# A change to a kernel

A Trainium2 kernel in raw Bass. Each change is traced through the code before it is run; then its result is given, and at the end why.

## The inputs

From the reference program:

~~~python
kernel_name = 'mk_hybrid_d1_jaxref_r8_30f164'
~~~

The reference program's inputs, by name, type and shape:

~~~text
L0_attn_a_x: float32 [8, 256, 128]
L0_attn_a_Qw: float32 [128, 128]
L0_attn_a_Kw: float32 [128, 128]
L0_attn_a_Vw: float32 [128, 128]
L0_attn_b_W_DQ: float32 [64, 8]
L0_attn_b_W_UQ: float32 [8, 64]
L0_attn_b_W_DKV: float32 [128, 8]
L0_attn_b_W_UKV: float32 [16, 128]
L0_attn_b_W_QR: float32 [64, 8]
L0_attn_b_W_KR: float32 [64, 8]
L0_attn_b_W_O: float32 [8, 8]
L0_attn_b_q_norm_w: float32 [8]
L0_attn_b_k_norm_w: float32 [8]
L0_ffn_ln1_g: float32 [128]
L0_ffn_ln1_b: float32 [128]
L0_ffn_ln2_g: float32 [128]
L0_ffn_ln2_b: float32 [128]
L0_ffn_wq: float32 [128, 128]
L0_ffn_bq: float32 [128]
L0_ffn_wk: float32 [128, 128]
L0_ffn_bk: float32 [128]
L0_ffn_wv: float32 [128, 128]
L0_ffn_bv: float32 [128]
L0_ffn_wo: float32 [128, 128]
L0_ffn_bo: float32 [128]
L0_ffn_gate_w: float32 [128, 8]
L0_ffn_gate_b: float32 [8]
L0_ffn_w1: float32 [8, 128, 512]
L0_ffn_b1: float32 [8, 512]
L0_ffn_w2: float32 [8, 512, 128]
L0_ffn_b2: float32 [8, 128]
~~~

## The kernel

This version passes the check below. Parts that the changes do not touch are left out, as marked.

~~~python
from contextlib import ExitStack
import concourse.bass as bass
from concourse import mybir
F32 = mybir.dt.float32
BF16 = mybir.dt.bfloat16
I32 = mybir.dt.int32
ALU = mybir.AluOpType
ACT = mybir.ActivationFunctionType
AX_X = mybir.AxisListType.X
P = 128
B, S = 8, 256
T = B * S
NT = T // P
CH = 512
NC = T // CH
H, DH = 16, 8
E, F = 8, 512
FC = F // P
NR = NT + E - 1
ROWS = 9 * DH
AUG = ROWS + 2
ROW = P + 1
SLOTS = 3
SLOT = H * S
LN_EPS = 1e-5
RMS_EPS = 1.1920929e-07
NEG = -1e30
HEAD_SCALE = DH ** -0.5
PB = P * S
QPARTS = 5
def at_least(eng, sem, count):
    if isinstance(count, int) and count <= 0:
        return
    eng.wait_ge(sem, count)
def hybrid_block_kernel(nc, a, out):
    ctx = ExitStack()
    with ctx:
        ctx.enter_context(nc.allow_non_contiguous_dma("small weights are laid out on load"))
        def sb(name, shape, dt=F32):
            return ctx.enter_context(nc.sbuf_tensor(name, shape, dt))
        def sems(prefix, names):
            each = {n: ctx.enter_context(nc.semaphore(prefix + "_" + n)) for n in names.split()}
            return each
        q_parts = nc.dram_tensor("q_parts", (B, QPARTS, P * S), BF16, kind="Internal")
        k_parts = nc.dram_tensor("k_parts", (B, 3, P * S), BF16, kind="Internal")
        routed_x = [nc.dram_tensor(f"routed_x{i}", (NR * P, ROW), F32, kind="Internal") for i in range(2)]
        moe_out = nc.dram_tensor("moe_out", (T + NR * P, P), F32, kind="Internal")
        X = sb("X", [P, T])
        HAT = sb("HAT", [P, NT * ROW])
        U = sb("U", [P, T])
        V = sb("V", [P, T])
        XT = sb("XT", [P, T])
        QP = sb("QP", [P, 3 * T], BF16)
        KP = sb("KP", [P, 3 * T], BF16)
        QS = sb("QS", [P, SLOTS * SLOT], BF16)
        KS = sb("KS", [P, SLOTS * SLOT], BF16)
        VP = sb("VP", [P, 2 * H * 32])
        PR = sb("PR", [P, 8 * CH])
        OT = sb("OT", [P, S])
        RC = sb("RC", [P, S])
        RES = sb("RES", [P, 2 * CH])
        MN = sb("MN", [P, 2 * 2 * 8])
        MHI = sb("MHI", [8, 2 * S], BF16)
        MLO = sb("MLO", [8, 2 * S], BF16)
# ... lines 65 to 69 left out
        WN = RES[:, 0:2 * P]
        WQ, WK, WV, WO = (sb(n, [P, P]) for n in ("WQ", "WK", "WV", "WO"))
        GW = sb("GW", [P, E])
        GBR = sb("GBR", [P, E])
        BVR = sb("BVR", [P, P])
        BOR = sb("BOR", [P, P])
        COLS = sb("COLS", [P, 8])
        BQ, BK, G1, BE1, G2, BE2, QNW, KNW = (COLS[:, i:i + 1] for i in range(8))
        EPS = sb("EPS", [P, 2])
        TABLE = sb("TABLE", [P, 1])
        BDQK = sb("BDQK", [P, 2 * P])
        BDQ, BDK = BDQK[:, 0:P], BDQK[:, P:2 * P]
        BDG, BDV, BDO = (sb(n, [P, P]) for n in ("BDG", "BDV", "BDO"))
        SMALL = sb("SMALL", [P, 64])
        IDF = sb("IDF", [P, P])
        IDB = sb("IDB", [P, P], BF16)
        MSK = sb("MSK", [P, 2 * P], BF16)
        MSKT = sb("MSKT", [P, P], BF16)
        TRI = sb("TRI", [P, P], BF16)
        ONB = sb("ONB", [P, P], BF16)
        SELN = [sb(f"SELN{g}", [P, P]) for g in range(2)]
        SELD = [sb(f"SELD{g}", [P, P]) for g in range(2)]
        BLK = sb("BLK", [P, P])
        BLKP = sb("BLKP", [P, P])
        REV = sb("REV", [P, E])
        J128 = sb("J128", [P, NT])
        I24 = sb("I24", [P, NR])
        ST = sb("ST", [P, NT * 6])
        tok = {n: sb("t_" + n, [P, NT]) for n in ("a", "b", "mean", "var", "std", "rstd", "c", "rt", "nm", "rs")}
        R = {n: RES[:, i * P:(i + 1) * P] for i, n in enumerate(("lg", "eq", "hot", "cnt", "s0", "s1", "slot"))}
        HOTB = sb("HOTB", [P, NT * E], BF16)
        RT_ = {n: sb("r_" + n, [P, E]) for n in ("n", "m0", "m1", "base")}
        TOP = sb("TOP", [P, NT])
        SLF = sb("SLF", [P, NT])
        SLOTI = sb("SLOTI", [P, NT], I32)
        CMP = RC[:, 0:NR * E]
        EXF = sb("EXF", [P, NR])
        EXI = sb("EXI", [P, NR], I32)
        IDS = sb("IDS", [P, NR], I32)
        bank = [ctx.enter_context(nc.psum_tensor(f"bank{i}", [P, CH], F32)) for i in range(8)]
        QT = QS[:, 0:2 * T].bitcast(F32)
        KT = QS[:, 2 * T:4 * T].bitcast(F32)
        PA = PR[:, 0:2 * S]
        PT = PR[:, 2 * S:4 * S]
        SQ, TOK = ([PR[:, o + i * CH:o + (i + 1) * CH] for i in range(2)] for o in (0, 2 * CH))
        MS, SD, INV = ([PR[:, 4 * CH + o + i * 64:4 * CH + o + (i + 1) * 64] for i in range(2)] for o in (0, P, 2 * P))
        KW, KK = PR[:, 5 * CH:6 * CH], PR[:, 6 * CH:7 * CH]
        TWS = V
        XS = [PR[:, i * ROW:(i + 1) * ROW] for i in range(4)]
        XST, YS, W1S, MIDT = ([PR[:, 4 * ROW + o + i * w:4 * ROW + o + (i + 1) * w] for i in range(n)]
                              for o, w, n in ((0, P, 2), (2 * P, P, 4), (6 * P, F, 2), (14 * P, F, 2)))
        FILL = QP[:, 0:2 * NR * ROW].bitcast(F32)
        GATH = XT
        RAW = [RES[:, g * S:(g + 1) * S] for g in range(2)]
# ... lines 124 to 139 left out
        FFN, ATTN_B = "ffn", "attention b"
        LAYERS = (FFN, ATTN_B, FFN)
        EARLY = 12
        s_out = ctx.enter_context(nc.semaphore("s_out"))
        counts = {"dve": 0, "act": 0}
        def dve_then(dve, ins):
            counts["dve"] += 1
            ins.then_inc(step["dve"], 1)
            dve.wait_ge(step["dve"], counts["dve"])
        def phase_end(eng, own, k):
            eng.drain().then_inc(own, 1)
            for other in (ph["pe"], ph["act"], ph["dve"], ph["pool"], ph["sp"]):
                if other is not own:
                    eng.wait_ge(other, k)
        def clear(eng, phase):
            for sem in phase.values():
                eng.sem_clear(sem)
        def tile_(buf, t, n=1):
            return buf[:, t * P:(t + n) * P]
        def hat_(t):
            return HAT[:, t * ROW:t * ROW + P]
        def stats(dve, src, t):
            return dve.bn_stats(ST[:, 6 * t:6 * t + 6], tile_(src, t))
        def part(buf, c, i):
            return buf[:, 6 * c * S:6 * (c + 1) * S].rearrange("p (b i s) -> p b i s", i=3, s=S)[:, :, i, :]
        def halves(x):
            return x.rearrange("p (b s) -> p b s", s=S)
        def ln_dve(dve, s, src, twice, first=0):
            for t in range(first, NT):
                last = stats(dve, src, t)
            if first < NT:
                dve_then(dve, last)
            st = ST[:, :].rearrange("p (t k) -> p t k", k=6)
            me, ve, mo, vo = (st[:, :, i] for i in (1, 2, 4, 5))
            ta, tb, mean, var = (tok[n][:, :] for n in ("a", "b", "mean", "var"))
            dve.tensor_tensor(ta, me, mo, ALU.subtract)
            dve.tensor_tensor(tb, ve, vo, ALU.add)
            dve_then(dve, dve.tensor_tensor(mean, me, mo, ALU.add))
            dve.tensor_scalar(mean, mean, 0.5, None, ALU.mult)
            dve_then(dve, dve.tensor_tensor(ta, ta, ta, ALU.mult))
            dve_then(dve, dve.scalar_tensor_tensor(out=var, in0=ta, scalar=float(P // 4), in1=tb,
                                                   op0=ALU.mult, op1=ALU.add))
            dve.tensor_scalar(var, var, 1.0 / P, None, ALU.mult).then_inc(s["var"], 1)
            dve.wait_ge(s["std"], 1)
            rstd = tok["rstd"][:, :]
            dve_then(dve, dve.reciprocal(rstd, tok["std"][:, :]))
            scale = rstd
            if twice:
                dve_then(dve, dve.tensor_tensor(ta, var, rstd, ALU.mult))
                dve.tensor_tensor(ta, ta, rstd, ALU.mult).then_inc(s["var2"], 1)
                dve.wait_ge(s["std2"], 1)
                dve_then(dve, dve.reciprocal(tb, tok["c"][:, :]))
                scale = tok["rt"][:, :]
                dve_then(dve, dve.tensor_tensor(scale, tb, rstd, ALU.mult))
            for t in range(NT):
                dve.tensor_scalar(hat_(t), tile_(src, t), mean[:, t:t + 1], scale[:, t:t + 1],
                                  ALU.subtract, ALU.mult).then_inc(s["hat"], 1)
        def ln_act(act, s, twice):
            act.activation(TABLE[:, :], EPS[:, 0:1], ACT.Sqrt)
            act.wait_ge(s["var"], 1)
            act.activation(tok["std"][:, :], tok["var"][:, :], ACT.Sqrt, bias=EPS[:, 0:1]).then_inc(s["std"], 1)
            if twice:
                act.wait_ge(s["var2"], 1)
                act.activation(tok["c"][:, :], tok["a"][:, :], ACT.Sqrt, bias=EPS[:, 0:1]).then_inc(s["std2"], 1)
        def transpose_pe(pe, s):
            for c in range(NC):
                pe.wait_ge(s["hat"], 4 * c + 4)
                for i in range(4):
                    last = pe.transpose(bank[c][:, i * P:(i + 1) * P], hat_(4 * c + i), IDF[:, :])
                last.then_inc(s["xt_ps"], 1)
        def transpose_act(act, s, gain=None, bias=None):
            for c in range(NC):
                act.wait_ge(s["xt_ps"], c + 1)
                dst = XT[:, c * CH:(c + 1) * CH]
                if gain is None:
                    act.activation(dst, bank[c][:, :], ACT.Copy).then_inc(s["xt"], 1)
                else:
                    act.activation(dst, bank[c][:, :], ACT.Identity, scale=gain, bias=bias).then_inc(s["xt"], 1)
        def attn_a_pe(pe):
            s = pa
            transpose_pe(pe, s)
            for c in range(NC):
# ... lines 222 to 230 left out
                for i in range(4):
                    last = pe.matmul(bank[c][:, i * P:(i + 1) * P], tile_(XT, 4 * c + i), wa["Vw"][:, :],
                                     start=True, stop=True)
                last.then_inc(s["v_ps"], 1)
            pe.wait_ge(s["q_ev"], NC)
            pe.wait_ge(s["k_ev"], NC)
            pe.wait_ge(s["v_ev"], NC)
            for step_ in range(NT + 2):
                t = step_
# ... lines 240 to 262 left out
        def attn_a_act(act):
# ... lines 264 to 267 left out
            for c in range(NC):
                act.wait_ge(s["q_ps"], c + 1)
                act.activation(QT[:, c * CH:(c + 1) * CH], bank[4 + c % 2][:, :], ACT.Copy).then_inc(s["q_ev"], 1)
                act.wait_ge(s["v_ps"], c + 1)
                act.activation(V[:, c * CH:(c + 1) * CH], bank[c][:, :], ACT.Copy).then_inc(s["v_ev"], 1)
            act.activation(TABLE[:, :], EPS[:, 0:1], ACT.Exp)
            for t in range(NT + 1):
# ... lines 275 to 287 left out
        def attn_a_dve(dve):
# ... lines 289 to 294 left out
            for step_ in range(NT + 2):
                t = step_
                if t < NT:
# ... lines 298 to 301 left out
                    dve.tensor_scalar(tok["nm"][:, t:t + 1], tok["a"][:, t:t + 1], -(float(P) ** -0.5), None,
                                      ALU.mult).then_inc(s["maxed"], 1)
                t = step_ - 2
                if 0 <= t < NT:
                    dve_then(dve, dve.reciprocal(tok["b"][:, t:t + 1], tok["rs"][:, t:t + 1]))
                    dve.wait_ge(s["o_ps"], t + 1)
                    dve.scalar_tensor_tensor(out=tile_(X, t), in0=bank[4 + t % 2][:, 0:P], scalar=tok["b"][:, t:t + 1],
                                             in1=tile_(X, t), op0=ALU.mult, op1=ALU.add).then_inc(s["done"], 1)
                    if t:
                        dve.wait_ge(s["done"], t)
                        stats(dve, X, t - 1)
        def slot_of(b):
            return (b % SLOTS) * SLOT
        def core_pe(pe, s, causal, wout):
# ... lines 316 to 348 left out
            def maxima(b, u):
                pe.wait_ge(s["maxed"], 16 * b + 8 * u + 8)
                at_least(pe, s["m_lo"], 2 * b + u)
                for qt in range(2):
                    last = pe.transpose(bank[5][0:8, u * S + qt * P:u * S + (qt + 1) * P],
                                        MN[:, u * 16 + qt * 8:u * 16 + qt * 8 + 8], IDF[:, :])
                last.then_inc(s["m_t"], 1)
# ... lines 356 to 372 left out
            def select(b, k):
                g = k % 2
                if k == 0:
                    pe.wait_ge(s["raw0"], b + 1)
                    at_least(pe, s["added"], b)
                if k == 1:
                    pe.wait_ge(s["raw1"], b + 1)
                o = (1 - k // 2) * S
                last = pe.matmul(bank[6][:, o:o + S], (SELD, SELN)[k // 2][g][:, :], RAW[g],
                                 start=(g == 0), stop=(g == 1))
                if k == 3:
                    last.then_inc(s["selected"], 1)
            def project(b):
                pe.wait_ge(s["normed"], b + 1)
                for i in range(2):
                    last = pe.matmul(bank[6][:, i * P:(i + 1) * P], OT[:, i * P:(i + 1) * P], wout[:, :],
                                     start=True, stop=True)
                last.then_inc(s["projected"], 1)
            def batch(b, now, before, last_):
                for n in range(H):
# ... lines 393 to 409 left out
                    if n == 14 and last_:
                        project(b - 2)
            pe.wait_ge(s_pre["q_done"], 2 * NC)
            pe.wait_ge(s_pre["v_ev"], NC)
            batch(0, True, False, False)
            batch(1, True, True, False)
# ... lines 416 to 419 left out
        def core_act(act, s, causal):
            def exps(b, n):
                act.wait_ge(s["st"], 16 * b + n + 1)
                if n % 4 == 0:
                    at_least(act, s["pv"], 4 * b + n // 4 - 1)
                w = CH - P if causal else CH
                act.activation(PR[:, (n % 8) * CH:(n % 8) * CH + w], bank[2 + n % 2][:, 0:w], ACT.Exp,
                               scale=HEAD_SCALE).then_inc(s["exped"], 1)
            def high(b, u):
                act.wait_ge(s["m_t"], 2 * b + u + 1)
                at_least(act, s["shift1"] if u else s["shift0"], 32 * b)
                act.activation(MHI[:, u * S:(u + 1) * S], bank[5][0:8, u * S:(u + 1) * S], ACT.Copy)\
                    .then_inc(s["m_hi"], 1)
            def raw(b, g):
                act.wait_ge(s["pv"], 4 * b + 2 * g + 2)
                at_least(act, s["selected"], b)
                act.activation(RAW[g], bank[7 if g else 4][:, 0:S], ACT.Copy).then_inc(s["raw1" if g else "raw0"], 1)
            def batch(b, now, before, last_):
                for n in range(H):
                    if before:
                        exps(b - 1, n)
                    if n == 2 and before:
                        high(b - 1, 1)
                    if n == 4 and last_:
                        raw(b - 2, 1)
                    if n == 10 and now:
                        high(b, 0)
                    if n == 13 and before:
                        raw(b - 1, 0)
            act.activation(TABLE[:, :], EPS[:, 0:1], ACT.Exp)
# ... lines 450 to 455 left out
        def core_dve(dve, s, acc):
            def maximum(b, n):
                dve.wait_ge(s["scored"], 16 * b + n + 1)
                if n % 8 == 0:
                    at_least(dve, s["m_t"], 2 * b - 1 + n // 8)
                u = n // 8
                o = MN[:, u * 16:(u + 1) * 16].rearrange("p (t n) -> p t n", n=8)[:, :, n % 8]
                dve.tensor_reduce(out=o, in_=bank[n % 2][:, :].rearrange("p (t k) -> p t k", k=S), axis=AX_X,
                                  op=ALU.max, negate=True).then_inc(s["maxed"], 1)
            def low(b, u):
                dve.wait_ge(s["m_hi"], 2 * b + u + 1)
                at_least(dve, s["shift1"] if u else s["shift0"], 32 * b)
                dve.tensor_tensor(MLO[:, u * S:(u + 1) * S], bank[5][0:8, u * S:(u + 1) * S],
                                  MHI[:, u * S:(u + 1) * S], ALU.subtract).then_inc(s["m_lo"], 1)
            def invert(b, i):
                dve.wait_ge(s["selected"], b + 1)
                dve.reciprocal(RC[:, i * P:(i + 1) * P], bank[6][:, S + i * P:S + (i + 1) * P]).then_inc(s["inverted"], 1)
            def divide(b):
                dve.wait_ge(s["inverted"], 2 * b + 2)
                at_least(dve, s["projected"], b)
                dve.tensor_tensor(OT[:, :], bank[6][:, 0:S], RC[:, :], ALU.mult).then_inc(s["normed"], 1)
            def add(b):
                dve.wait_ge(s["projected"], b + 1)
                d = acc[:, bass.ds(b * S, S)]
                dve.tensor_tensor(d, d, bank[6][:, 0:S], ALU.add).then_inc(s["added"], 1)
            def batch(b, now, before, last_):
                for n in range(H):
                    if now:
                        maximum(b, n)
                    if n == 3 and before:
                        low(b - 1, 1)
                    if n == 4 and not now and before:
                        dve.wait_ge(s["added"], EARLY // 2)
                        for t in range(EARLY):
                            stats(dve, acc, t)
                    if n in (9, 10) and last_:
                        invert(b - 2, n - 9)
                    if n == 11 and now:
                        low(b, 0)
                    if n == 12 and last_:
                        divide(b - 2)
                    if n == 15 and last_:
                        add(b - 2)
            batch(0, True, False, False)
            batch(1, True, True, False)
# ... lines 501 to 506 left out
        def core_pool(pool, s, inner):
            def pad(b):
                src = V[:, bass.ds(b * S, S)].rearrange("p (k j r d) -> p k j r d", k=2, j=4, r=4)
                dst = VP[:, :].rearrange("p (k j r c) -> p k j r c", k=2, j=4, r=4)
                for r in range(4):
                    at_least(pool, s["pv"], 4 * b - 3 + r)
                    o = 16 * (r % 2)
                    pool.tensor_copy(dst[:, :, :, r, o:o + DH], src[:, :, :, r, :]).then_inc(s["v_padded"], 1)
            pool.wait_ge(s_pre["v_ev"], NC)
            pad(0)
            if inner:
# ... lines 518 to 520 left out
        def core_sp(sp, s, parts):
            def store_parts(c):
                sp.wait_ge(s_pre["q_done"], 2 * (c + 1))
                sp.dma_start(bass.AP(k_parts, 6 * c * PB, [[S, P], [PB, 6], [1, S]]),
                             KP[:, 6 * c * S:6 * (c + 1) * S].rearrange("p (x s) -> p x s", s=S)).then_inc(parts[c], 16)
                for b in (2 * c, 2 * c + 1):
                    for first, n in ((0, 3), (3, 2)):
                        sp.dma_start(bass.AP(q_parts, (QPARTS * b + first) * PB, [[S, P], [PB, n], [1, S]]),
                                     QP[:, 3 * b * S:(3 * b + n) * S].rearrange("p (i s) -> p i s", s=S))\
                            .then_inc(parts[c], 16)
            def load(b):
                sp.wait_ge(parts[b // 2], 80)
                at_least(sp, s["st"], 16 * (b - SLOTS + 1))
                sem, o = (s["qk_in0"], s["qk_in1"])[b % 2], slot_of(b)
                for i in range(3):
                    rows = slice(3 * DH * i, 3 * DH * (i + 1))
                    sp.dma_start(QS[rows, o:o + SLOT],
                                 bass.AP(q_parts, (QPARTS * b + i) * PB, [[SLOT, 3 * DH], [1, SLOT]])).then_inc(sem, 16)
                    sp.dma_start(KS[rows, o:o + SLOT],
                                 bass.AP(k_parts, 3 * b * PB, [[SLOT, 3 * DH], [1, SLOT]])).then_inc(sem, 16)
            def ready(b):
                sp.wait_ge((s["qk_in0"], s["qk_in1"])[b % 2], 96 * (b // 2 + 1))
                sp.sem_inc(s["qk_ready"], 1)
            def shift(b, u):
                sp.wait_ge(s["m_lo"], 2 * b + u + 1)
                o = slot_of(b) + u * 8 * S
                for row, m in ((ROWS, MHI), (ROWS + 1, MLO)):
                    sp.dma_start(QS[row:row + 1, o:o + 8 * S].rearrange("o (n t) -> o n t", t=S),
                                 m[:, u * S:(u + 1) * S]).then_inc(s["shift1"] if u else s["shift0"], 16)
            for c in range(NC):
                store_parts(c)
                if c == 1:
                    load(0)
                if c == 2:
                    load(1)
            ready(0)
            for b in range(B + 1):
                if 1 <= b < B - 1:
                    load(b + 1)
                if b >= 1:
                    shift(b - 1, 1)
                if b < B:
                    shift(b, 0)
                if b + 1 < B:
                    ready(b + 1)
        def second_parts(act, s, c):
            for i, buf in enumerate((QP, KP)):
                act.wait_ge(s["r2"], 2 * c + i + 1)
                act.activation(part(buf, c, 1), halves(RES[:, i * CH:(i + 1) * CH]), ACT.Copy).then_inc(s["ka"], 1)
        def third_parts(pool, s):
            for c in range(NC):
                for i, buf in enumerate((QP, KP)):
                    pool.wait_ge(s["ka"], 2 * c + i + 1)
                    pool.tensor_tensor(part(buf, c, 2), halves(RES[:, i * CH:(i + 1) * CH]), part(buf, c, 1),
                                       ALU.subtract).then_inc(s["q_done"], 1)
        def ffn_pre_pe(pe, s):
            transpose_pe(pe, s)
            for c in range(NC):
                pe.wait_ge(s["xt"], c + 1)
                xc = XT[:, c * CH:(c + 1) * CH]
                at_least(pe, s["r2"], 2 * (c - 1))
                pe.matmul(bank[4 + c % 2][:, :], WQ[:, :], xc, start=True, stop=True).then_inc(s["q_ps"], 1)
                pe.matmul(bank[6 + c % 2][:, :], WK[:, :], xc, start=True, stop=True).then_inc(s["k_ps"], 1)
                for i in range(4):
                    last = pe.matmul(bank[c][:, i * P:(i + 1) * P], tile_(XT, 4 * c + i), WV[:, :],
                                     start=True, stop=True)
                last.then_inc(s["v_ps"], 1)
        def ffn_pre_act(act, s):
            ln_act(act, s, True)
            transpose_act(act, s, G1, BE1)
            for c in range(NC):
                for i, (sem, bk, bias, buf) in enumerate(((s["q_ps"], 4, BQ, QP), (s["k_ps"], 6, BK, KP))):
                    act.wait_ge(sem, c + 1)
                    act.activation(part(buf, c, 0), halves(bank[bk + c % 2][:, :]), ACT.Identity, bias=bias)\
                        .then_inc(s["qa"], 1)
                second_parts(act, s, c)
        def ffn_pre_dve(dve, s, first):
            ln_dve(dve, s, X, True, first)
            for c in range(NC):
                for i, (bk, bias, buf) in enumerate(((4, BQ, QP), (6, BK, KP))):
                    dve.wait_ge(s["qa"], 2 * c + i + 1)
                    at_least(dve, s["q_done"], 2 * (c - 1) + i + 1)
                    dve.scalar_tensor_tensor(out=halves(RES[:, i * CH:(i + 1) * CH]), in0=halves(bank[bk + c % 2][:, :]),
                                             scalar=bias, in1=part(buf, c, 0), op0=ALU.add, op1=ALU.subtract)\
                        .then_inc(s["r2"], 1)
                dve.wait_ge(s["v_ps"], c + 1)
                dve.tensor_tensor(V[:, c * CH:(c + 1) * CH].rearrange("p (t n) -> p t n", n=P),
                                  bank[c][:, :].rearrange("p (t n) -> p t n", n=P),
                                  BVR[:, :].rearrange("p (o n) -> p o n", o=1).to_broadcast([P, 4, P]), ALU.add)\
                    .then_inc(s["v_ev"], 1)
        def inner_residual(pool, s):
            for t in range(NT):
                pool.wait_ge(s["hat"], t + 1)
                pool.tensor_scalar(tile_(U, t), hat_(t), tok["c"][:, t:t + 1], None, ALU.mult)\
                    .then_inc(s["u0"], 1)
            pool.wait_ge(s["u0"], NT)
            u = U[:, :].rearrange("p (t n) -> p t n", n=P)
            pool.tensor_tensor(u, u, BOR[:, :].rearrange("p (o n) -> p o n", o=1).to_broadcast([P, NT, P]), ALU.add)\
                .then_inc(s["u0"], 1)
        def expert_reg(eng, i):
            return eng.value_load(EXI[0:1, i:i + 1], min_val=0, max_val=E - 1)
        def ffn_post_pe(pe, s, first_layer):
            v = dict(hat=s["v_hat"], xt_ps=s["v_xt_ps"])
            transpose_pe(pe, v)
            for t in range(NT):
                if t % 4 == 0:
# ... lines 627 to 661 left out
        def ffn_post_act(act, s):
            ln_act(act, dict(var=s["v_var"], std=s["v_std"]), False)
            transpose_act(act, dict(xt_ps=s["v_xt_ps"], xt=s["v_xt"]), G2, BE2)
            for k in range(NR + 1):
                i = k
                if i < NR:
                    act.wait_ge(s["x_t"], i + 1)
                    at_least(act, s["up"], i - 1)
                    act.activation(XST[i % 2], bank[i % 2][:, 0:P], ACT.Identity, scale=G2, bias=BE2).then_inc(s["x_tb"], 1)
                i = k - 1
                if i >= 0:
                    act.wait_ge(s["mid"], i + 1)
                    act.activation(MIDT[i % 2], MIDT[i % 2], ACT.Relu).then_inc(s["relu"], 1)
        def ffn_post_dve(dve, s, rows, first_layer, last_layer):
            ln_dve(dve, dict(var=s["v_var"], std=s["v_std"], hat=s["v_hat"]), U, False, EARLY)
            dve.wait_ge(s["logits"], 1)
            def te(buf):
                return buf.rearrange("p (t e) -> p t e", e=E)
            def over_t(row):
                return row.rearrange("p (o e) -> p o e", o=1).to_broadcast([P, NT, E])
            def over_e(col):
                return col.rearrange("p (t o) -> p t o", o=1).to_broadcast([P, NT, E])
            lg, eq, hot, cnt, s0, s1, sl = (te(R[n]) for n in ("lg", "eq", "hot", "cnt", "s0", "s1", "slot"))
            dve_then(dve, dve.tensor_tensor(lg, te(bank[4][:, 0:P]), over_t(GBR[:, :]), ALU.add))
            dve_then(dve, dve.tensor_reduce(out=TOP[:, :], in_=lg, axis=AX_X, op=ALU.max))
            dve_then(dve, dve.tensor_tensor(eq, lg, over_e(TOP[:, :]), ALU.is_equal))
            dve_then(dve, dve.tensor_tensor(eq, eq, over_t(REV[:, :]), ALU.mult))
            dve_then(dve, dve.tensor_reduce(out=TOP[:, :], in_=eq, axis=AX_X, op=ALU.max))
            dve_then(dve, dve.tensor_tensor(hot, over_e(TOP[:, :]), over_t(REV[:, :]), ALU.is_equal))
# ... lines 691 to 694 left out
            for d in (1, 2, 4, 8):
                dve.tensor_copy(dst[:, 0:d, :], src[:, 0:d, :])
                dve_then(dve, dve.tensor_tensor(dst[:, d:, :], src[:, d:, :], src[:, 0:NT - d, :], ALU.add))
                src, dst, other = dst, other, dst
            total = src[:, NT - 1, :]
            cmp_n = CMP[:, 0:E * NT].rearrange("p (e j) -> p e j", j=NT)
            dve_then(dve, dve.tensor_tensor(cmp_n, total.rearrange("p (e o) -> p e o", o=1).to_broadcast([P, E, NT]),
                                            J128[:, :].rearrange("p (o j) -> p o j", o=1).to_broadcast([P, E, NT]),
                                            ALU.is_gt))
            dve_then(dve, dve.tensor_reduce(out=RT_["n"][:, :], in_=cmp_n, axis=AX_X, op=ALU.add))
            a_, b_ = RT_["n"], RT_["m0"]
            for d in (1, 2, 4):
                dve.tensor_copy(b_[:, 0:d], a_[:, 0:d])
                dve_then(dve, dve.tensor_tensor(b_[:, d:E], a_[:, d:E], a_[:, 0:E - d], ALU.add))
                a_, b_ = b_, (RT_["m1"] if b_ is RT_["m0"] else RT_["m0"])
            ends = a_
            dve_then(dve, dve.tensor_tensor(RT_["base"][:, :], ends[:, :], RT_["n"][:, :], ALU.subtract))
            dve_then(dve, dve.tensor_scalar(RT_["base"][:, :], RT_["base"][:, :], float(P), None, ALU.mult))
            dve_then(dve, dve.tensor_tensor(sl, src, cnt, ALU.subtract))
            dve_then(dve, dve.tensor_tensor(sl, te(bank[5][:, 0:P]), sl, ALU.add))
            dve_then(dve, dve.tensor_tensor(sl, sl, over_t(RT_["base"][:, :]), ALU.add))
            dve_then(dve, dve.tensor_tensor(sl, sl, hot, ALU.mult))
            dve_then(dve, dve.tensor_reduce(out=SLF[:, :], in_=sl, axis=AX_X, op=ALU.add))
            dve.tensor_copy(SLOTI[:, :], SLF[:, :]).then_inc(s["slots"], 1)
            cmp_i = CMP[:, :].rearrange("p (i e) -> p i e", e=E)
# ... lines 720 to 729 left out
            def first_weights(i):
                at_least(dve, s["up"], i - 1)
                dve.tensor_copy(W1S[i % 2], W1[:, bass.ds(expert[i] * F, F)]).then_inc(s["w1"], 1)
            first_weights(0)
            first_weights(1)
            for k in range(1, NR + 2):
                i = k - 1
                if i < NR:
# ... lines 738 to 740 left out
                    dve.tensor_tensor(MIDT[i % 2].rearrange("p (c t) -> p c t", t=P),
                                      bank[2 + i % 2][:, :].rearrange("p (c t) -> p c t", t=P),
                                      bias.to_broadcast([P, FC, P]), ALU.add).then_inc(s["mid"], 1)
                    dve.tensor_copy(IDS[:, i:i + 1], XS[i % 4][:, P:ROW].bitcast(I32)).then_inc(s["ids"], 1)
                i = k + 1
# ... lines 746 to 749 left out
                if 0 <= i < NR:
                    dve.wait_ge(s["down"], i + 1)
                    at_least(dve, rows[f"out{i % 4}"], 16 * (i // 4))
                    dve.tensor_tensor(YS[i % 4], bank[6 + i % 2][:, 0:P], B2R[:, bass.ds(expert[i] * P, P)], ALU.add)\
                        .then_inc(s["y"], 1)
            for c in range(NC):
                c4 = slice(c * CH, (c + 1) * CH)
                dve.tensor_tensor(X[:, c4], X[:, c4], U[:, c4], ALU.add).then_inc(s["xu"], 1)
            dve.wait_ge(s["xu"], NC)
            for c in range(NC):
                c4 = slice(c * CH, (c + 1) * CH)
                dve.wait_ge(s[f"back{c}"], 16)
                dve.tensor_tensor(X[:, c4], X[:, c4], GATH[:, c4], ALU.add).then_inc(s["done"], 1)
                if not last_layer:
                    dve.wait_ge(s["done"], c + 1)
                    for t in range(4 * c, 4 * c + 4):
                        stats(dve, X, t)
        def rows_of(t):
            return bass.IndirectOffsetOnAxis(SLOTI[:, t:t + 1], 0)
        def ffn_post_pool(pool, s, rows, rx):
            pool.wait_ge(s["slots"], 1)
            for t in range(NT):
                pool.indirect_dma_start(bass.AP(rx, 0, [[ROW, NR * P], [1, ROW]]), rows_of(t),
                                        HAT[:, t * ROW:(t + 1) * ROW], None).then_inc(rows["scattered"], 16)
            for i in range(NR):
                pool.wait_ge(s["ids"], i + 1)
                pool.wait_ge(s["y"], i + 1)
                pool.indirect_dma_start(bass.AP(moe_out, 0, [[P, T + NR * P], [1, P]]),
                                        bass.IndirectOffsetOnAxis(IDS[:, i:i + 1], 0), YS[i % 4], None)\
                    .then_inc(rows[f"out{i % 4}"], 16)
        def ffn_post_sp(sp, s, rows, rx, last_layer):
# ... lines 781 to 786 left out
            for i in range(4):
                sp.wait_ge(rows[f"out{i}"], 16 * ((NR - 1 - i) // 4 + 1))
            for c in range(NC):
                sp.dma_start(GATH[:, c * CH:(c + 1) * CH].rearrange("p (t c) -> p t c", c=P),
                             bass.AP(moe_out, c * CH * P, [[P, P], [P * P, CH // P], [1, P]])).then_inc(s[f"back{c}"], 16)
            if last_layer:
                for c in range(NC):
                    sp.wait_ge(s["done"], c + 1)
                    sp.dma_start(bass.AP(out.tensor, c * CH * P, [[P, P], [P * P, CH // P], [1, P]]),
                                 X[:, c * CH:(c + 1) * CH].rearrange("p (t c) -> p t c", c=P)).then_inc(s_out, 16)
                sp.wait_ge(s_out, 16 * NC)
        def b_small_pe(pe):
            pe.wait_ge(prep["repeated"], 1)
            pe.matmul(bank[7][:, 0:P], TWS[0:64, 0:P], TWS[0:64, P:2 * P], start=True, stop=True)
            pe.matmul(bank[7][:, P:2 * P], TWS[:, 2 * P:3 * P], TWS[:, 3 * P:4 * P], start=True, stop=True)
            pe.matmul(bank[7][:, 2 * P:3 * P], TWS[0:64, 4 * P:5 * P], TWS[0:64, 5 * P:6 * P], start=True, stop=True)
            pe.matmul(bank[7][:, 3 * P:4 * P], TWS[:, 2 * P:3 * P], TWS[:, 6 * P:7 * P], start=True, stop=True)\
                .then_inc(prep["product"], 1)
        GROUPS = NT // 2
        QKB, VB = (7, 0, 3), (1, 2)
        def b_pre_pe(pe, s):
            transpose_pe(pe, s)
            for step_ in range(GROUPS + 2):
                g = step_
                c = g // 2
                if g < GROUPS:
                    pe.wait_ge(s["xt"], 2 if c == 0 else NC)
                    at_least(pe, s["scaled"], g - 2)
                    for i in range(2):
                        last = pe.matmul(bank[QKB[g % 3]][:, i * S:(i + 1) * S], tile_(XT, 2 * g + i), BDQK[:, :],
                                         start=True, stop=True)
                    last.then_inc(s["qk_ps"], 1)
                    if g % 2 == 0:
                        at_least(pe, s["v_ev"], c - 1)
                    for i in range(2):
                        o = (2 * (g % 2) + i) * P
                        last = pe.matmul(bank[VB[c % 2]][:, o:o + P], tile_(XT, 2 * g + i), BDV[:, :],
                                         start=True, stop=True)
                    if g % 2:
                        last.then_inc(s["v_ps"], 1)
                g = step_ - 2
                c = g // 2
                if g >= 0:
                    pe.wait_ge(s["scaled"], g + 1)
                    if g % 2 == 0:
                        at_least(pe, s["r2"], 2 * c - 1)
                        at_least(pe, s["kw"], c)
                    for i in range(2):
                        for x in range(2):
                            o = (2 * (g % 2) + i) * P
                            last = pe.transpose(bank[4 + x][:, o:o + P], TOK[g % 2][:, (2 * i + x) * P:(2 * i + x + 1) * P],
                                                IDF[:, :])
                    last.then_inc(s["turned"], 1)
                    if g % 2 == 0:
                        at_least(pe, s["kk"], c)
                        pe.matmul(bank[6][:, :], BDG[:, :], XT[:, c * CH:(c + 1) * CH], start=True, stop=True)\
                            .then_inc(s["g_ps"], 1)
        def b_pre_act(act, s):
            ln_act(act, s, False)
            transpose_act(act, s)
            for step_ in range(GROUPS + 3):
                g = step_
                if g < GROUPS:
                    act.wait_ge(s["qk_ps"], g + 1)
                    at_least(act, s["ms"], g - 1)
                    act.activation(SQ[g % 2], bank[QKB[g % 3]][:, :], ACT.Square).then_inc(s["sq"], 1)
                g = step_ - 1
                if 0 <= g < GROUPS:
                    act.wait_ge(s["ms"], g + 1)
                    act.activation(SD[g % 2], MS[g % 2], ACT.Sqrt, bias=EPS[:, 1:2], scale=1.0 / DH)\
                        .then_inc(s["sd"], 1)
                if step_ % 2 or step_ < 4:
                    continue
                c = (step_ - 4) // 2
                act.wait_ge(s["turned"], 2 * c + 2)
                at_least(act, s["kk"], c)
                act.activation(KW, bank[5][:, :], ACT.Identity, scale=KNW).then_inc(s["kw"], 1)
                act.activation(part(QP, c, 0), halves(bank[4][:, :]), ACT.Identity, scale=QNW).then_inc(s["qa"], 1)
                act.wait_ge(s["v_ps"], c + 1)
                act.activation(V[:, c * CH:(c + 1) * CH], bank[VB[c % 2]][:, :], ACT.Copy).then_inc(s["v_ev"], 1)
                act.wait_ge(s["kk"], c + 1)
                act.activation(part(KP, c, 0), halves(KK), ACT.Copy).then_inc(s["qa"], 1)
                second_parts(act, s, c)
        def b_small_dve(dve):
            def tiled(dst, src, by_head, n):
                rep = src.rearrange("p (o d) -> p o d", o=1) if by_head else src.rearrange("p (d o) -> p d o", o=1)
                shape = [n, H, DH] if by_head else [n, DH, H]
                view = dst.rearrange("p (a b) -> p a b", b=shape[2])
                return dve.tensor_copy(view, rep.to_broadcast(shape))
            tiled(TWS[0:64, 0:P], SMALL[0:64, 0:8], True, 64)
            tiled(TWS[0:64, P:2 * P], SMALL[0:64, 8:16], False, 64)
            tiled(TWS[:, 2 * P:3 * P], SMALL[:, 16:24], True, P)
            tiled(TWS[:, 3 * P:4 * P], SMALL[:, 24:32], False, P)
            tiled(TWS[0:64, 4 * P:5 * P], SMALL[0:64, 40:48], True, 64)
            tiled(TWS[0:64, 5 * P:6 * P], SMALL[0:64, 48:56], False, 64)
            tiled(TWS[:, 6 * P:7 * P], SMALL[:, 32:40], True, P).then_inc(prep["repeated"], 1)
            dve.tensor_tensor(BDO[:, :].rearrange("p (h o) -> p h o", o=DH),
                              BLK[:, :].rearrange("p (h o) -> p h o", o=DH),
                              SMALL[:, 56:64].rearrange("p (x o) -> p x o", x=1).to_broadcast([P, H, DH]), ALU.mult)
            dve.wait_ge(prep["product"], 1)
            for i, (dst, blk) in enumerate(((BDQ, BLKP), (BDK, BLKP), (BDG, BLKP), (BDV, BLK))):
                last = dve.tensor_tensor(dst[:, :], bank[7][:, i * P:(i + 1) * P], blk[:, :], ALU.mult)
            last.then_inc(prep["blocks"], 1)
        def b_pre_dve(dve, s, first):
            ln_dve(dve, s, X, False, first)
            def by_head(x):
                return x.rearrange("p (y n) -> p y n", n=H)
            for step_ in range(GROUPS + 3):
                g = step_
                if g < GROUPS:
                    dve.wait_ge(s["sq"], g + 1)
                    at_least(dve, s["sd"], g - 1)
                    dve.tensor_reduce(out=by_head(MS[g % 2]), in_=SQ[g % 2].rearrange("p (y d n) -> p y n d", d=DH, n=H),
                                      axis=AX_X, op=ALU.add).then_inc(s["ms"], 1)
                g = step_ - 1
                if 0 <= g < GROUPS:
                    dve.wait_ge(s["sd"], g + 1)
                    dve_then(dve, dve.reciprocal(INV[g % 2], SD[g % 2]))
                    at_least(dve, s["turned"], g - 1)
                    inv = INV[g % 2].rearrange("p (y o n) -> p y o n", o=1, n=H).to_broadcast([P, 4, DH, H])
                    dve.tensor_tensor(TOK[g % 2].rearrange("p (y d n) -> p y d n", d=DH, n=H),
                                      bank[QKB[g % 3]][:, :].rearrange("p (y d n) -> p y d n", d=DH, n=H), inv, ALU.mult)\
                        .then_inc(s["scaled"], 1)
                if step_ % 2 or step_ < 4:
                    continue
                c = (step_ - 4) // 2
                dve.wait_ge(s["turned"], 2 * c + 2)
                dve.wait_ge(s["g_ps"], c + 1)
                at_least(dve, s["qa"], 2 * c)
                at_least(dve, s["r2"], 2 * c)
                dve.wait_ge(s["kw"], c + 1)
                dve.tensor_tensor(KK, bank[6][:, :], KW, ALU.add).then_inc(s["kk"], 1)
                dve.wait_ge(s["qa"], 2 * c + 1)
                at_least(dve, s["q_done"], 2 * c - 1)
                dve.scalar_tensor_tensor(out=halves(RES[:, 0:CH]), in0=halves(bank[4][:, :]), scalar=QNW,
                                         in1=part(QP, c, 0), op0=ALU.mult, op1=ALU.subtract).then_inc(s["r2"], 1)
                dve.wait_ge(s["kk"], c + 1)
                dve.wait_ge(s["qa"], 2 * c + 2)
                at_least(dve, s["q_done"], 2 * c)
                dve.tensor_tensor(halves(RES[:, CH:2 * CH]), halves(KK), part(KP, c, 0), ALU.subtract)\
                    .then_inc(s["r2"], 1)
        def parts_of(p):
            return (p["parts0"], p["parts1"], p["parts2"], p["parts3"])
        block = ctx.enter_context(nc.Block())
        @block.sync
        def _(sp):
            sp.dma_start(X[:, :].rearrange("p (t c) -> p t c", c=P),
                         bass.AP(a["x"].tensor, 0, [[P, P], [P * P, NT], [1, P]])).then_inc(ld["x"], 16)
            for n in ("Qw", "Kw", "Vw"):
                sp.dma_start(wa[n][:, :], a[n]).then_inc(ld["wa"], 16)
            def column(dst, name, dims, first=0):
                sp.dma_start(dst, bass.AP(a[name].tensor, first, dims)).then_inc(ld["small"], 16)
            def repeated(dst, name, n, sem):
                sp.dma_start(dst, bass.AP(a[name].tensor, 0, [[0, P], [1, n]])).then_inc(sem, 16)
            for dst, name in ((WN[:, 0:P], "wq"), (WN[:, P:2 * P], "wk"), (WV[:, :], "wv"), (WO[:, :], "wo")):
                sp.dma_start(dst, a[name]).then_inc(ld["ffn"], 16)
            sp.dma_start(GW[:, :], a["gate_w"]).then_inc(ld["ffn"], 16)
            repeated(GBR[:, :], "gate_b", E, ld["ffn"])
            repeated(BVR[:, :], "bv", P, ld["ffn"])
            repeated(BOR[:, :], "bo", P, ld["ffn"])
            for dst, name in ((G1, "ln1_g"), (BE1, "ln1_b"), (G2, "ln2_g"), (BE2, "ln2_b")):
                column(dst, name, [[1, P], [1, 1]])
            for dst, name in ((BQ, "bq"), (BK, "bk")):
                for d in range(DH):
                    column(dst[H * d:H * (d + 1), :], name, [[DH, 4], [4 * DH, 4]], d)
            for dst, name in ((QNW, "q_norm_w"), (KNW, "k_norm_w")):
                column(dst, name, [[1, DH], [0, H]])
            column(SMALL[0:64, 0:8], "W_DQ", [[8, 64], [1, 8]])
            column(SMALL[0:64, 8:16], "W_UQ", [[1, 64], [64, 8]])
            column(SMALL[:, 16:24], "W_DKV", [[8, P], [1, 8]])
            column(SMALL[:, 24:40], "W_UKV", [[1, P], [P, 16]])
# ... lines 958 to 978 left out
            phase_end(sp, ph["sp"], k)
            for n, layer in enumerate(LAYERS):
                if n:
                    clear(sp, s_post)
# ... lines 983 to 995 left out
        def _(pool):
            built = 0
            def done(ins, k=1):
                nonlocal built
                ins.then_inc(cst["pool"], 1)
                built += 1
                if k:
                    pool.wait_ge(cst["pool"], built)
            def where(buf, pattern, cm, base, op, fill):
                done(pool.affine_select(out=buf, in_=buf, compare_op=op, fill=fill, base=base, pattern=pattern,
                                        channel_multiplier=cm))
            for buf, v in ((IDF, 0.0), (IDB, 0.0), (MSK, NEG), (MSKT, 0.0), (TRI, 1.0), (BLK, 1.0), (BLKP, 1.0),
                           (SELN[0], 0.0), (SELN[1], 0.0), (SELD[0], 0.0), (SELD[1], 0.0)):
                done(pool.memset(buf[:, :], v))
            done(pool.memset(MSK[:, 0:P], 0.0))
            for buf in (IDF, IDB):
                where(buf[:, :], [[-1, P]], 1, 0, ALU.not_equal, 1.0)
            where(MSK[:, 0:P], [[-1, P]], 1, 0, ALU.is_ge, NEG)
            where(MSKT[:, :], [[1, P]], -1, 0, ALU.is_ge, NEG)
# ... lines 1015 to 1036 left out
            pool.wait_ge(ld["ffn"], 128)
            for i, dst in enumerate((WQ, WK)):
                src = WN[:, i * P:(i + 1) * P].rearrange("p (j r d) -> p j r d", j=4, r=4)
                view = dst[:, :].rearrange("p (d r j) -> p d r j", r=4, j=4)
# ... lines 1041 to 1043 left out
            phase_end(pool, ph["pool"], k)
            for n, layer in enumerate(LAYERS):
                third_parts(pool, s_pre)
                core_pool(pool, s_core, layer is FFN)
# ... lines 1048 to 1113 left out
_A, _B, _FF = "L0_attn_a_", "L0_attn_b_", "L0_ffn_"
_NAMES = {n: _A + n for n in ("x", "Qw", "Kw", "Vw")}
# ... lines 1116 to 1118 left out
def kernel(**inputs):
# ... lines 1120 to 1124 left out
    for short, name in _NAMES.items():
        arr = np.ascontiguousarray(inputs[name])
        arrays[f"in_{short}"] = arr
        args[short] = nc.dram_tensor(f"in_{short}", arr.shape, mybir.dt.from_np(arr.dtype), kind="ExternalInput").ap()
    out = nc.dram_tensor("out_x", (B, S, P), F32, kind="ExternalOutput").ap()
# ... lines 1130 to 1133 left out
~~~

## The check

Each version is built for the chip and then run in the instruction-level simulator with its race detector on. The run must end, and the outputs must be finite and agree with the reference within bounds. A version can fail by a data race, a semaphore race, a deadlock, NaN or inf, wrong values, a read of memory that it has not written, or a refusal by the build. The simulator fills memory that was never written with NaN and refuses most reads of bytes that still belong to an earlier tile.

## Change 1, to the kernel above

~~~diff
--- before.py
+++ after.py
@@ -563,10 +563,9 @@
                     shift(b, 0)
                 if b + 1 < B:
                     ready(b + 1)
-        def second_parts(act, s, c):
-            for i, buf in enumerate((QP, KP)):
-                act.wait_ge(s["r2"], 2 * c + i + 1)
-                act.activation(part(buf, c, 1), halves(RES[:, i * CH:(i + 1) * CH]), ACT.Copy).then_inc(s["ka"], 1)
+        def second_part(act, s, c, i):
+            act.wait_ge(s["r2"], 2 * c + i + 1)
+            act.activation(part((QP, KP)[i], c, 1), halves(RES[:, i * CH:(i + 1) * CH]), ACT.Copy).then_inc(s["ka"], 1)
         def third_parts(pool, s):
             for c in range(NC):
                 for i, buf in enumerate((QP, KP)):
@@ -593,7 +592,8 @@
                     act.wait_ge(sem, c + 1)
                     act.activation(part(buf, c, 0), halves(bank[bk + c % 2][:, :]), ACT.Identity, bias=bias)\
                         .then_inc(s["qa"], 1)
-                second_parts(act, s, c)
+                for i in range(2):
+                    second_part(act, s, c, i)
         def ffn_pre_dve(dve, s, first):
             ln_dve(dve, s, X, True, first)
             for c in range(NC):
@@ -844,7 +844,7 @@
         def b_pre_act(act, s):
             ln_act(act, s, False)
             transpose_act(act, s)
-            for step_ in range(GROUPS + 3):
+            for step_ in range(GROUPS + 5):
                 g = step_
                 if g < GROUPS:
                     act.wait_ge(s["qk_ps"], g + 1)
@@ -855,18 +855,22 @@
                     act.wait_ge(s["ms"], g + 1)
                     act.activation(SD[g % 2], MS[g % 2], ACT.Sqrt, bias=EPS[:, 1:2], scale=1.0 / DH)\
                         .then_inc(s["sd"], 1)
-                if step_ % 2 or step_ < 4:
-                    continue
+                c = (step_ - 6) // 2
+                if step_ % 2 == 0 and 0 <= c < NC:
+                    second_part(act, s, c, 1)
                 c = (step_ - 4) // 2
-                act.wait_ge(s["turned"], 2 * c + 2)
-                at_least(act, s["kk"], c)
-                act.activation(KW, bank[5][:, :], ACT.Identity, scale=KNW).then_inc(s["kw"], 1)
-                act.activation(part(QP, c, 0), halves(bank[4][:, :]), ACT.Identity, scale=QNW).then_inc(s["qa"], 1)
-                act.wait_ge(s["v_ps"], c + 1)
-                act.activation(V[:, c * CH:(c + 1) * CH], bank[VB[c % 2]][:, :], ACT.Copy).then_inc(s["v_ev"], 1)
-                act.wait_ge(s["kk"], c + 1)
-                act.activation(part(KP, c, 0), halves(KK), ACT.Copy).then_inc(s["qa"], 1)
-                second_parts(act, s, c)
+                if step_ % 2 == 0 and 0 <= c < NC:
+                    act.wait_ge(s["turned"], 2 * c + 2)
+                    at_least(act, s["kk"], c)
+                    act.activation(KW, bank[5][:, :], ACT.Identity, scale=KNW).then_inc(s["kw"], 1)
+                    act.activation(part(QP, c, 0), halves(bank[4][:, :]), ACT.Identity, scale=QNW).then_inc(s["qa"], 1)
+                c = (step_ - 5) // 2
+                if step_ % 2 and 0 <= c < NC:
+                    act.wait_ge(s["kk"], c + 1)
+                    act.activation(part(KP, c, 0), halves(KK), ACT.Copy).then_inc(s["qa"], 1)
+                    second_part(act, s, c, 0)
+                    act.wait_ge(s["v_ps"], c + 1)
+                    act.activation(V[:, c * CH:(c + 1) * CH], bank[VB[c % 2]][:, :], ACT.Copy).then_inc(s["v_ev"], 1)
         def b_small_dve(dve):
             def tiled(dst, src, by_head, n):
                 rep = src.rearrange("p (o d) -> p o d", o=1) if by_head else src.rearrange("p (d o) -> p d o", o=1)
@@ -891,7 +895,7 @@
             ln_dve(dve, s, X, False, first)
             def by_head(x):
                 return x.rearrange("p (y n) -> p y n", n=H)
-            for step_ in range(GROUPS + 3):
+            for step_ in range(GROUPS + 4):
                 g = step_
                 if g < GROUPS:
                     dve.wait_ge(s["sq"], g + 1)
@@ -907,24 +911,23 @@
                     dve.tensor_tensor(TOK[g % 2].rearrange("p (y d n) -> p y d n", d=DH, n=H),
                                       bank[QKB[g % 3]][:, :].rearrange("p (y d n) -> p y d n", d=DH, n=H), inv, ALU.mult)\
                         .then_inc(s["scaled"], 1)
-                if step_ % 2 or step_ < 4:
-                    continue
                 c = (step_ - 4) // 2
-                dve.wait_ge(s["turned"], 2 * c + 2)
-                dve.wait_ge(s["g_ps"], c + 1)
-                at_least(dve, s["qa"], 2 * c)
-                at_least(dve, s["r2"], 2 * c)
-                dve.wait_ge(s["kw"], c + 1)
-                dve.tensor_tensor(KK, bank[6][:, :], KW, ALU.add).then_inc(s["kk"], 1)
-                dve.wait_ge(s["qa"], 2 * c + 1)
-                at_least(dve, s["q_done"], 2 * c - 1)
-                dve.scalar_tensor_tensor(out=halves(RES[:, 0:CH]), in0=halves(bank[4][:, :]), scalar=QNW,
-                                         in1=part(QP, c, 0), op0=ALU.mult, op1=ALU.subtract).then_inc(s["r2"], 1)
-                dve.wait_ge(s["kk"], c + 1)
-                dve.wait_ge(s["qa"], 2 * c + 2)
-                at_least(dve, s["q_done"], 2 * c)
-                dve.tensor_tensor(halves(RES[:, CH:2 * CH]), halves(KK), part(KP, c, 0), ALU.subtract)\
-                    .then_inc(s["r2"], 1)
+                if step_ % 2 == 0 and 0 <= c < NC:
+                    dve.wait_ge(s["g_ps"], c + 1)
+                    at_least(dve, s["qa"], 2 * c)
+                    at_least(dve, s["r2"], 2 * c)
+                    dve.wait_ge(s["kw"], c + 1)
+                    dve.tensor_tensor(KK, bank[6][:, :], KW, ALU.add).then_inc(s["kk"], 1)
+                    dve.wait_ge(s["qa"], 2 * c + 1)
+                    at_least(dve, s["q_done"], 2 * c - 1)
+                    dve.scalar_tensor_tensor(out=halves(RES[:, 0:CH]), in0=halves(bank[4][:, :]), scalar=QNW,
+                                             in1=part(QP, c, 0), op0=ALU.mult, op1=ALU.subtract).then_inc(s["r2"], 1)
+                c = (step_ - 5) // 2
+                if step_ % 2 and 0 <= c < NC:
+                    dve.wait_ge(s["qa"], 2 * c + 2)
+                    at_least(dve, s["q_done"], 2 * c)
+                    dve.tensor_tensor(halves(RES[:, CH:2 * CH]), halves(KK), part(KP, c, 0), ALU.subtract)\
+                        .then_inc(s["r2"], 1)
         def parts_of(p):
             return (p["parts0"], p["parts1"], p["parts2"], p["parts3"])
         block = ctx.enter_context(nc.Block())
~~~

### Trace

1. The diff, hunk by hunk.
 - Hunk 1: `second_parts` (loop over QP, KP) becomes `second_part(act, s, c, i)`. It waits on r2, reads RES half i, writes part 1 of QP or KP and increments ka.
 - Hunk 2: `ffn_pre_act` calls it for i = 0, 1.
 - Hunk 3: the `b_pre_act` loop goes from `GROUPS + 3` to `GROUPS + 5`.
 - Hunk 4: the `b_pre_act` tail is split. Even steps do `second_part(c, 1)` for c = (step-6)//2, then KW from bank 5 and part 0 of QP from bank 4 for c = (step-4)//2. Odd steps do part 0 of KP from KK, `second_part(c, 0)` and the V copy from bank VB[c%2] (v_ev) for c = (step-5)//2.
 - Hunk 5: the `b_pre_dve` loop goes to `GROUPS + 4`.
 - Hunk 6: its tail is split. Even steps do KK and the QP residual into RES[0:CH]; odd steps do the KP residual into RES[CH:2*CH]. The tail's waits on `turned` and `kk` are removed.

2. Hunks 1 and 2. For each c, the old loop waited r2 >= 2c+1, did the copy, waited r2 >= 2c+2, did the copy. The new pair of calls emits the same instructions in the same order with the same counts. `ffn_pre_act` is unchanged in effect.

3. Loop bounds. GROUPS = NT//2 = 8 and NC = 4.
 - ACT steps run 0 to 12. KW/QP parts fall on steps 4, 6, 8, 10 (c = 0..3), KP/V parts on 5, 7, 9, 11, and `second_part(c, 1)` on 6, 8, 10, 12.
 - DVE steps run 0 to 11, with even work at 4, 6, 8, 10 and odd work at 5, 7, 9, 11.
 - At step 4, (4-6)//2 = -1 is excluded; at step 12, (12-4)//2 = 4 is excluded.
 Every chunk is covered once, so the totals of qa, ka, r2, v_ev and kk are unchanged.

4. Removed DVE waits. `dve.wait_ge(s["turned"], 2 * c + 2)` guarded the reads of bank 4. The remaining `dve.wait_ge(s["kw"], c + 1)` follows ACT's KW, which itself waits turned >= 2c+2, so bank 4 is complete by then. The second removed wait, kk >= c+1, guarded the KK read in the KP residual. That read now waits qa >= 2c+2, incremented by the ACT copy of KK, which waited kk >= c+1. Both removals close transitively.

5. Order of the qa and ka counts on ACT. For c = 0, qa reaches 1 at step 4 (QP) and 2 at step 5 (KP). At step 6 QP of c = 1 gives 3. For ka, `second_part(0, 0)` is at step 5, `second_part(0, 1)` at step 6, `second_part(1, 0)` at step 7. The order is still 1, 2, 3, which matches the Pool waits `2 * c + i + 1`.

6. r2 order on DVE: QP residual at step 4 gives 1, KP residual at step 5 gives 2, QP at step 6 gives 3. That agrees with `act.wait_ge(s["r2"], 2 * c + i + 1)`. RES[0:CH] reuse for c = 1 waits q_done >= 1, after Pool has consumed the QP half of c = 0; the KP half waits q_done >= 2. RES overwrites are covered.

7. Does the moved V copy still release the V banks when PE needs them? PE reads the count here: `if g % 2 == 0: at_least(pe, s["v_ev"], c - 1)` with c = g//2.
 - g = 0: c = 0, count -1, no wait.
 - g = 2: c = 1, count 0, no wait.
 - g = 4: c = 2, count 1, so PE waits v_ev >= 1.
 - g = 6: c = 3, count 2.
 At step 4 PE first issues the QK matmuls into bank QKB[1] = 0 and `last.then_inc(s["qk_ps"], 1)` raises qk_ps to 5. Then it stops at v_ev >= 1 before writing bank VB[0] = 1. These waits are on the one PE instruction stream, so PE step 5 (qk_ps to 6) comes after this wait in program order. The PE reorder described in the Trainium skill's TensorE page is only a pull-ahead of weight loads; matmuls stay in program order.

8. ACT's side, by hand.
 - Step 4 waits qk_ps >= 5, which PE has given, and ms >= 3 for SQ reuse; it does SQ for g = 4 and SD for g = 3.
 - Step 4 tail, c = 0: waits turned >= 2. PE's transposes for g = 1 occur at PE step 3, ahead of its step 4, so turned reaches 2. KW and the QP part follow; kw = 1, qa = 1.
 - Step 5 begins with `act.wait_ge(s["qk_ps"], g + 1)` at g = 5, that is qk_ps >= 6. Only after it come `act.wait_ge(s["sq"...` type work, SD for g = 4, and then the odd tail with the first V copy and its v_ev increment.

9. Correction to step 8: ACT has no wait on sq; the step-5 waits before the tail are qk_ps >= 6, ms >= 4 and ms >= 5. The point about order stands: v_ev = 1 lies after qk_ps >= 6 in ACT's stream.

10. Can anything else raise either semaphore? In the attention b pre phase v_ev is incremented only by `act.activation(V[...], bank[VB[c % 2]]...)`, and qk_ps only by PE's QK matmul. PE at step 4 waits for v_ev >= 1, which ACT gives after qk_ps >= 6; qk_ps = 6 comes from PE step 5, behind that same wait. The two wait on each other. A leftover v_ev from the preceding FFN layer would hide this, but the count-from-one waits such as `pe.wait_ge(s_pre["v_ev"], NC)` need a reset value per layer; the lines that clear s_pre are left out.

11. The old code as a cross-check of the count: the V copy sat in the tail of ACT step 4, needing qk_ps >= 5, v_ps >= 1 (PE step 1) and no later PE step. PE's wait at g = 4 was then met, so the distance of two banks was just enough; one step later it is not.

12. Remaining places, briefly. DVE at step 4 does KK after g_ps >= 1, issued at PE step 2, so kk = 1 arrives; this side is not the blocker. DVE then stops at sq >= 6, behind ACT. Operands are unchanged in kind: ACT reads PSUM and SBUF, and Pool touches only SBUF. No builder concern shows in the printed lines.

13. Weighing: the waits removed in DVE close through kw and qa, and the counts agree. The moved V copy forms a cycle on every schedule: PE at g = 4 on v_ev >= 1, ACT at step 5 on qk_ps >= 6. No unordered access precedes it in the printed lines. The forecast is a hang in the attention b layer.

Verdict before the run: it deadlocks (chance of passing: 3 in 100).

### Result

The version deadlocked.

~~~text
DeadlockException: Deadlock detected!
simulate(): machine quiescent with 25 timeline(s) still parked — deadlock:
  core 0 I-1329: parked on SemWait { wait: SyncWait { sync_type: semaphore, id: 158, ant_name: Some("p_ka"), wait_mode: sem_ge_imm, wait_value: Some(1), wait_reg: None }, receive_overhead_ns: 35 }
  core 0 I-2234: parked on SemWait { wait: SyncWait { sync_type: semaphore, id: 148, ant_name: Some("p_qk_ps"), wait_mode: sem_ge_imm, wait_value: Some(6), wait_reg: None }, receive_overhead_ns: 4 }
  core 0 I-432: parked on SemWait { wait: SyncWait { sync_type: semaphore, id: 160, ant_name: Some("p_q_done"), wait_mode: sem_ge_imm, wait_value: Some(2), wait_reg: None }, receive_overhead_ns: 0 }
  core 0 I-4465: parked on SemWait { wait: SyncWait { sync_type: semaphore, id: 149, ant_name: Some("p_sq"), wait_mode: sem_ge_imm, wait_value: Some(6), wait_reg: None }, receive_overhead_ns: 11 }
[cut]
~~~

## Trying a fix

Step 10 found this cycle. I-2234's `p_qk_ps` 6 is ACT at g = 5; `p_sq` 6 (DVE), `p_ka` 1 (Pool) and `p_q_done` 2 (`store_parts(0)`) follow behind. PE's `v_ev` wait is not in the cut message. The V copy must precede step 5.

~~~diff
--- before.py
+++ after.py
@@ -865,4 +865,6 @@
                     act.activation(KW, bank[5][:, :], ACT.Identity, scale=KNW).then_inc(s["kw"], 1)
                     act.activation(part(QP, c, 0), halves(bank[4][:, :]), ACT.Identity, scale=QNW).then_inc(s["qa"], 1)
+                    act.wait_ge(s["v_ps"], c + 1)
+                    act.activation(V[:, c * CH:(c + 1) * CH], bank[VB[c % 2]][:, :], ACT.Copy).then_inc(s["v_ev"], 1)
                 c = (step_ - 5) // 2
                 if step_ % 2 and 0 <= c < NC:
@@ -870,6 +872,4 @@
                     act.activation(part(KP, c, 0), halves(KK), ACT.Copy).then_inc(s["qa"], 1)
                     second_part(act, s, c, 0)
-                    act.wait_ge(s["v_ps"], c + 1)
-                    act.activation(V[:, c * CH:(c + 1) * CH], bank[VB[c % 2]][:, :], ACT.Copy).then_inc(s["v_ev"], 1)
         def b_small_dve(dve):
             def tiled(dst, src, by_head, n):
~~~

The V copy at ACT step 4 needs `v_ps` 1 from PE step 1, so PE passes g = 4; at step 6, `v_ps` 2 likewise precedes PE's wait for `v_ev` 2. The split residuals remain: `second_part(c, 1)` waits for `r2` from DVE's previous odd step, and `q_done` guards each half of RES. No further cycle appears through ACT step 12. The remaining risk is a race hidden by the hang or a dependence in left-out lines. Chance of passing: 91 in 100.

The patched version passed the check.

The pass confirms the cure: the V copy alone goes back to the even tail, so only its later place is given up, and the split residuals remain. The cause's "must precede step 5" is too strict: step 5 itself would do, ahead of `act.wait_ge(s["qk_ps"], g + 1)`. The first two hunks were not tested alone, and the patched version was not run on a chip.

## Why change 1 failed

The rule comes from the code: each engine runs its waits in stream order, so a release that stands behind a wait cannot come while the engine that is to satisfy that wait is itself held for the release. Before the change, the V copy stood in the even tail, ahead of the next step's `act.wait_ge(s["qk_ps"], g + 1)`. The same semaphores would hang a chip (not run).

The trace in hindsight. The forecast was right. Steps 7, 8 and 10 decided it, and what they say of the order of the waits holds.

Step 9 rightly withdraws step 8's remark that ACT waits on sq, and its "ms >= 4 and ms >= 5" holds: `at_least(act, s["ms"], g - 1)` gives 4 at g = 5, and SD for g = 4 needs 5.

Step 10 left open whether a leftover v_ev could hide the cycle, since the clears of s_pre are left out. The hang settles that no such value did. The pass of the patched version bears out steps 4 to 6: the removed DVE waits and the new count order brought no fault in the check.

To carry over. When an instruction whose increment another engine waits for moves to a later place in its own stream, list the waits that now precede it there, and check that none needs, directly or through further engines, an increment that comes only after the wait for that release.
